# A change to a kernel

A Trainium2 kernel in raw Bass. Each change is traced through the code before it is run; then its result is given, and at the end why.

## The inputs

From the reference program:

~~~python
kernel_name = 'mk_gnn_ffn_d1_gnn_r8_8d9202'
~~~

The reference program's inputs, by name, type and shape:

~~~text
x: float32 [6250, 256]
src: int32 [206250]
dst: int32 [206250]
L0_gnn_W: float32 [256, 256]
L0_gnn_b: float32 [256]
L0_gnn_prelu_a: float32 [256]
L0_ffn_Wr: float32 [256, 8]
L0_ffn_br: float32 [8]
L0_ffn_W1: float32 [8, 256, 512]
L0_ffn_b1: float32 [8, 512]
L0_ffn_W2: float32 [8, 512, 256]
L0_ffn_b2: float32 [8, 256]
L0_ffn_gamma: float32 [256]
L0_ffn_beta: float32 [256]
~~~

## The kernel

This version passes the check below. Parts that the changes do not touch are left out, as marked.

~~~python
import itertools
from contextlib import ExitStack
import concourse.bass as bass
from concourse import mybir
ALU = mybir.AluOpType
ACT = mybir.ActivationFunctionType
AXX = mybir.AxisListType.X
F32 = mybir.dt.float32
F32R = mybir.dt.float32r
BF16 = mybir.dt.bfloat16
I32 = mybir.dt.int32
U32 = mybir.dt.uint32
ds = bass.ds
P = 128
LN_EPS = 1e-5
CAPACITY_FACTOR = 1.25
TOP_K = 2
# ... lines 18 to 24 left out
SG = GROUPS // STEPS
# ... lines 26 to 33 left out
def edge_columns(E):
    assert RANGE % (2 * SC) == 0
# ... lines 36 to 38 left out
def gnn_ffn_kernel(nc, a, out, E):
    x, src, dst, pairs = a["x"], a["src"], a["dst"], a["pairs"]
    N, D = out.shape
    NX, _, F = a["W1"].shape
    T = -(-N // P)
    REST = N - (T - 1) * P
    KD, KF = D // P, F // P
# ... lines 46 to 50 left out
    assert GROUPS == 1 << GROUP_BITS and NCUT * T <= 512
# ... lines 52 to 62 left out
    CAP = float(-(-N * CAPACITY_FACTOR // NX))
    GT = 3
    NG = (T - 1) // GT
# ... lines 66 to 70 left out
    assert COUNT_AT + GROUPS == T
    assert FIX_ENDS[-1] == HELD and FIX_ENDS[HELD - 1] < FIRST
    ROOT = float(D) ** 0.5
    WARM = (12, 12, 8)
    CF = TOP_K * KF
    assert T % 4 == 1 and T == NG * GT + 1 and NG % 2 == 0
    assert T * P << POS_BITS < 1 << 24 and COLS % SEGS == 0 and SEG <= 256 and SEGS * USED % SC == 0
    assert HSTEPS % 2 == 0 and STEPS % 2 == 0 and KEYS <= 512 and MID <= 256
    assert CUTS == (WINDOWS[0][0], WINDOWS[1][0], WINDOWS[0][1], WINDOWS[2][0], WINDOWS[1][1], WINDOWS[2][1]) and CUTS[0] == 0 and CUTS[-1] == GN
    x1_dram = nc.dram_tensor("x1_dram", (T * P, D), F32, kind="Internal").ap()
    h_table = nc.dram_tensor("h_table", (T * P, 2 * D), F32, kind="Internal").ap()
    with ExitStack() as ctx:
        def sb(name, shape, dt=F32):
            return ctx.enter_context(nc.sbuf_tensor(name, shape, dt))
        def sem(name):
            return ctx.enter_context(nc.semaphore(name))
        x_parts = [(0, 4), (4, 12), (12, 24), (24, 36), (36, T)]
        ident = sb("ident", [P, P])
# ... lines 89 to 95 left out
        dinv = sb("dinv", [P, T])
        eps = sb("eps", [P, 1])
        neg_half = sb("neg_half", [P, 1])
        bias_bc = sb("bias_bc", [P, D])
        slope_bc = sb("slope_bc", [P, D])
        gamma_bc = sb("gamma_bc", [P, D])
        beta_bc = sb("beta_bc", [P, D])
# ... lines 103 to 108 stand in the diff
        row_i = sb("row_i", [ROWS, 1], I32)
        row_g = sb("row_g", [ROWS, 1], I32)
        row_j = sb("row_j", [ROWS, 1], I32)
        row_key = sb("row_key", [ROWS, 1])
        row_is = sb("row_is", [ROWS, CPG])
        first_key = sb("first_key", [ROWS, T])
        unsorted = sb("unsorted", [P, 1])
# ... lines 116 to 155 left out
        route = sb("route", [1, 12, NX])
        route_ix = sb("route_ix", [1, 8], U32)
        zmean = sb("zmean", [P, KD])
        wts = sb("wts", [P, TOP_K])
        b1e = sb("b1e", [P, TOP_K, KF])
# ... lines 161 to 165 left out
        assert nc.sbuf_base <= TAB_AT, (nc.sbuf_base, TAB_AT)
        def tenants(at, end=REGION_END):
            place_at = [at]
            def take(name, shape, dt=F32):
# ... lines 170 to 174 left out
                assert place_at[0] <= end
# ... lines 176 to 228 left out
        x1f, zf, zb, x1b = (room(n, [P, 2, GT, D]) for n in ("x1f", "zf", "zb", "x1b"))
        pre = room("pre", [P, GT, D])
        res = room("res", [P, 2, D])
        b2e = room("b2e", [P, TOP_K, D])
        b2w = room("b2w", [P, D])
# ... lines 234 to 237 left out
        banks = [ctx.enter_context(nc.psum_tensor(f"bank{i}", [P, 512], F32)) for i in range(8)]
        h_ps, turn_ps, deg = banks[0:2], banks[2:4], banks[4]
        cum_ps, off_ps, flag_ps = banks[5], banks[6], banks[7]
        adj_ps, acc, zsum, rt_ps = banks[0:SG], banks[4:6], banks[6], banks[7]
# ... lines 242 to 251 left out
        weights_in = sem("weights_in")
# ... lines 253 to 319 left out
        dst_free = sem("dst_free")
        rows_in = [sem(f"rows_in{u}") for u in range(U)]
        loc_ready = sem("loc_ready")
        onehot_ready = sem("onehot_ready")
        slot_free = sem("slot_free")
        zsum_ready = sem("zsum_ready")
        rt = sem("rt")
# ... lines 327 to 333 stand in the diff
        x1_in = [sem(f"x1_in{k}") for k in range(2)]
        shift_ready = sem("shift_ready")
        z_made = sem("z_made")
        prep = sem("prep")
        z_turned = sem("z_turned")
        zh_kept = sem("zh_kept")
        zl_kept = sem("zl_kept")
        h1_made = sem("h1_made")
        g_made = sem("g_made")
        gl_made = sem("gl_made")
        y_made = sem("y_made")
        norm = sem("norm")
        pow_ready = sem("pow_ready")
        done = sem("done")
        res_stored = sem("res_stored")
# ... lines 349 to 359 stand in the diff
        def hold(eng, semaphore, value):
            eng.wait_ge(semaphore, value)
            eng.sem_inc(held, 1)
        def tile(buf, t):
            return buf[:, ds(t, 1), :].rearrange("p o d -> p (o d)")
        def high_part(t):
            return tab[:, t, 0:D]
# ... lines 367 to 370 left out
        def tab_made(eng):
            eng.wait_ge(lo_made, T - HELD)
            eng.wait_ge(lo_fixed, HELD)
        def is_dense(eng):
            eng.wait_ge(flag_ready, 1)
            return eng.value_load(flag[0:1, 0:1], min_val=0, max_val=EDGES + CPG * T * ROWS) == 0
        def by_runs(eng):
            eng.wait_ge(runs_flag_ready, 1)
            return eng.value_load(runs_flag[0:1, 0:1], min_val=0, max_val=EDGES + P * SEGS) == 0
        def block_edges(eng, d):
            return (eng.value_load(table[0:1, 0, ds(d, 1)], min_val=0, max_val=EDGES),
                    eng.value_load(table[0:1, 1, ds(d, 1)], min_val=1, max_val=MAXB),
# ... lines 383 to 396 stand in the diff
            sp.dma_start(dst_all[:, 0:COLS], dst[0:EDGES].rearrange("(p c) -> p c", p=P)).then_inc(edges_in, 16)
            with nc.allow_non_contiguous_dma(reason="the edge after each partition's last, once"):
                sp.dma_start(dst_all[:, COLS:COLS + 1], dst[COLS:COLS + EDGES].rearrange("(p c) -> p c", p=P)[:, 0:1]).then_inc(edges_in, 16)
            sp.dma_start(W[:, :, 1:D + 1], a["W"].rearrange("(k p) n -> p k n", p=P)).then_inc(w_in, 16)
# ... lines 401 to 406 stand in the diff
            with sp.If(is_dense(sp)):
                sp.wait_ge(acc_ready, T)
            with sp.Else():
                tab_made(sp)
                sp.dma_start(dst_gen[:, :], dst[0:EDGES].rearrange("(p c) -> p c", p=P)).then_inc(g_dst_in, 16)
                sp.dma_start(h_table.rearrange("(t p) d -> p t d", p=P), tab[:, :, :].bitcast(F32)).then_inc(h_stored, 16)
                sp.wait_ge(table_ready, 1)
                with sp.Fori(0, T) as d:
                    start, n, first = block_edges(sp, d)
                    with sp.Fori(0, n) as j:
                        b = first + j
                        at = nc.s_assert_within(start + j * BATCH, 0, EDGES, skip_runtime_bounds_check_because="a block's last batch starts before its last edge")
                        def edges(t, lo, hi):
                            return t[ds(at, BATCH)].rearrange("(p u) -> p u", u=U)[:, lo:hi]
                        for h, (lo, hi) in enumerate(PARTS):
                            sp.wait_ge(slot_free, b * U + hi)
                            sp.dma_start(src_ix[h][:, :], edges(src, lo, hi)).then_inc(src_in[h], 16)
# ... lines 424 to 430 stand in the diff
                sp.wait_ge(res_stored, t * 16 + 16)
                sp.sem_inc(res_free, 1)
            with sp.Fori(0, T // 2) as i:
                for k in range(2):
                    store(i * 2 + k, k, P)
            store(T - 1, 0, REST)
        @block.gpsimd
        def _(pool):
            g = nc.gpsimd
            pool.sem_inc(x1_out, 2)
            pool.sem_inc(prep, 2 * PREP)
            for buf, value in ((ident[:, :], 0.0), (eps[:, :], LN_EPS), (ones[:, :], 1.0), (W[:, :, 0:1], -1.0 / (D * ROOT))):
                g.memset(buf, value).then_inc(first_consts, 1)
            pool.wait_ge(first_consts, N_FIRST - 1)
            g.affine_select(out=ident[:, :], in_=ident[:, :], compare_op=ALU.not_equal, fill=1.0, base=0,
# ... lines 446 to 465 left out
            def load_tile(d, k):
                g.dma_start(xin[:, k, :], x[ds(d * P, P), :]).then_inc(tile_in[k], 16)
# ... lines 468 to 471 left out
            def add_bias(d):
                hold(pool, low_kept, d + 3)
                pool.wait_ge(epi, d * EPI + (EPI + 1))
                g.tensor_tensor(low_b[:, :], low[:, :], bias_bc[:, :], ALU.add).then_inc(low_biased, 1)
            def store_x1(d, k):
                hold(pool, epi, d * EPI + (2 * EPI + 4))
                g.dma_start(x1_dram[ds(d * P, P), :], x1[:, k, :]).then_inc(x1_stored[k], 16)
            def finish_x1(k, stored):
                hold(pool, x1_stored[k], stored)
                pool.sem_inc(x1_out, 1)
            def add_z(d, k, n):
                hold(pool, zsum_done, d + 2)
                pool.wait_ge(epi, d * EPI + 3 * EPI)
                g.tensor_tensor(zacc[0:n, :], zacc[0:n, :], zst[0:n, k, :], ALU.add).then_inc(zsum_done, 1)
            def load_x1():
                for k in range(2):
                    g.dma_start(x1f[:, k, :, :], x1_group(k, GT)).then_inc(x1_in[k], 16)
            with pool.If(is_dense(pool)):
                def load_edges(d, k):
                    hold(pool, raw_free, d + 1)
                    g.tensor_copy(edge_ix[k][:, :], starts[:, ds(d, 1)]).then_inc(edge_ix_ready, 1)
                    hold(pool, edge_ix_ready, d + 1)
# ... lines 494 to 498 left out
                def add_loop(d, k):
                    hold(pool, bank_kept, d * (STEPS * SG) + (STEPS * SG + SG))
                    own = adj[k][:, ds(d * P, P)]
                    g.tensor_tensor(own, own.bitcast(F32), ident[:, :], ALU.add).then_inc(loop_added, 1)
# ... lines 503 to 532 left out
                with pool.Fori(0, T // 2 - 2) as i:
# ... lines 534 to 539 left out
            with pool.Else():
# ... lines 541 to 545 left out
                def gathers(d, nodes):
                    load_tile(d, 0)
                    _, n, first = block_edges(pool, d)
                    with pool.Fori(0, n) as j:
                        b = first + j
                        for h, (lo, hi) in enumerate(PARTS):
                            pool.wait_ge(src_in[h], (b + 1) * 16)
                            for u in range(lo, hi):
                                hold(pool, slot_free, b * U + (u + 1))
# ... lines 555 to 562 left out
                with pool.Fori(0, T - 1) as d:
# ... lines 564 to 568 left out
            def bc(row, n):
                return row[:, :].rearrange("p (o d) -> p o d", o=1).to_broadcast([P, n, D])
            def prepare(gr, k, n, ahead):
                hold(pool, done, gr * (2 * GT) + 2 * GT)
                hold(pool, z_made, gr * GT + n)
                g.tensor_tensor(zb[:, k, 0:n, :], zf[:, k, 0:n, :], bc(b2w, n), ALU.add).then_inc(prep, 1)
                g.tensor_tensor(x1b[:, k, 0:n, :], x1f[:, k, 0:n, :], bc(beta_bc, n), ALU.add).then_inc(prep, 1)
                if ahead:
                    hold(pool, prep, gr * PREP + 3 * PREP)
                    g.dma_start(x1f[:, k, 0:ahead, :], x1_group(gr + 2, ahead)).then_inc(x1_in[k], 16)
# ... lines 579 to 588 stand in the diff
                    power(gr * GT + m)
                prepare(gr + 2, k, n, ahead)
            with pool.Fori(0, NG // 2 - 2) as i:
                for k in range(2):
                    powers_and_next(i * 2 + k, k, GT, GT)
            powers_and_next(NG - 4, 0, GT, 1)
            powers_and_next(NG - 3, 1, GT, 0)
            powers_and_next(NG - 2, 0, 1, 0)
            for t in range((NG - 1) * GT, T):
                power(t)
        @block.vector
        def _(dve):
# ... lines 601 to 611 left out
            dve.sem_inc(zl_kept, KD)
            dve.sem_inc(gl_made, 2)
            dve.sem_inc(norm, 2 * NORM)
            dve.sem_inc(done, 4 * GT)
            def x_stats(tiles):
                for t in tiles:
# ... lines 618 to 621 left out
            def x_variance(tiles):
                settled()
                for t in tiles:
# ... lines 625 to 629 left out
            step(v.scalar_tensor_tensor(out=mark[1][:, :], in0=dst_all[:, 0:COLS], scalar=float(1 << POS_BITS), in1=position[:, :],
                                        op0=ALU.mult, op1=ALU.add))
            dve.wait_ge(w_mean, 1)
            for k in range(KD):
                v.scalar_tensor_tensor(out=W[:, k, 1:D + 1], in0=cum_ps[:, 0:D], scalar=-1.0 / D, in1=W[:, k, 1:D + 1],
                                       op0=ALU.mult, op1=ALU.add).then_inc(w_centred, 1)
            dve.wait_ge(rise_made, 1)
            settled()
            step(v.scalar_tensor_tensor(out=mark[0][:, :], in0=rise[:, :], scalar=0.0, in1=mark[1][:, :], op0=ALU.is_gt, op1=ALU.mult))
# ... lines 639 to 645 left out
            v.tensor_scalar(over_run[:, :], runs[:, :, USED], 0.0, None, ALU.is_gt, ALU.add, accum_out=overfull[:, :]).then_inc(found, 1)
# ... lines 647 to 664 left out
            def one_hot(hot, numbers, values):
                n, c = hot.shape[1], hot.shape[2]
                return v.tensor_tensor(hot, numbers, values.rearrange("p (o c) -> p o c", o=1).to_broadcast([P, n, c]), ALU.is_equal)
            among = pro[0]
            with dve.If(by_runs(dve)):
                for c in range(RSTEPS):
# ... lines 671 to 679 left out
                    v.tensor_tensor(hot_run[k], hot_run[k], by_pair(2), ALU.mult).then_inc(ones_ready, 1)
                    if c:
                        x_stats(dve_tiles[c - 1:c])
            with dve.Else():
                pro[0] = among
                x_stats(dve_tiles[0:RSTEPS - 1])
                def degree_step(c, k):
                    dve.wait_ge(counted, c + 1)
                    one_hot(hot_src[:, k, :, :], iota_src[:, :, :], low7[:, ds(c * SC, SC)]).then_inc(ones_ready, 1)
                    one_hot(hot_blk[k], iota_src[:, 0:T, :], high[:, ds(c * SC, SC)]).then_inc(ones_ready, 1)
# ... lines 690 to 710 left out
            v.tensor_scalar(deg_loop[:, :], deg_sb[:, :], 1.0, None, ALU.add).then_inc(deg_kept, 1)
            def root_of(lo, hi):
                v.scalar_tensor_tensor(out=scale[:, lo:hi], in0=xmv[:, lo:hi, 1], scalar=LN_EPS, in1=deg_loop[:, lo:hi],
                                       op0=ALU.add, op1=ALU.mult).then_inc(root_in, 1)
# ... lines 715 to 721 left out
            v.tensor_scalar(first_key[:, :], block_key[:, :], row_key[:, :], None, ALU.add).then_inc(decoded, 1)
# ... lines 723 to 734 left out
            v.tensor_scalar(width[:, :, :], width[:, :, :], float(P), None, ALU.is_gt, ALU.add, accum_out=lost[:, :]).then_inc(lost_made, 1)
# ... lines 736 to 741 left out
            v.tensor_scalar(starts[:, :], pick[:, 0, :], 2.0, None, ALU.mult).then_inc(starts_ready, 1)
# ... lines 743 to 758 left out
            def low_of(t):
                dve.wait_ge(hi_made, t - HELD + 1)
                v.scalar_tensor_tensor(out=low_part(t), in0=h_ps[t % 2][:, 1:D + 1], scalar=scale[:, t:t + 1],
                                       in1=high_part(t).bitcast(F32), op0=ALU.mult, op1=ALU.subtract).then_inc(lo_made, 1)
            def fix_low(t):
                dve.wait_ge(hi_fixed, t + 1)
                v.scalar_tensor_tensor(out=low_part(t), in0=unscaled(t), scalar=scale[:, t:t + 1],
                                       in1=high_part(t).bitcast(F32), op0=ALU.mult, op1=ALU.subtract).then_inc(lo_fixed, 1)
            def last_tiles(between):
# ... lines 768 to 778 left out
                dve.wait_ge(weights_in, N_WEIGHTS)
            def x1_sum(d, k, alone):
# ... lines 781 to 784 left out
                v.scalar_tensor_tensor(out=agg[:, :], in0=acc[k][:, 0:D], scalar=dinv[:, ds(d, 1)], in1=low_b[:, :],
                                       op0=ALU.mult, op1=ALU.add).then_inc(epi, 1)
                x1_slope(e)
            def x1_slope(e):
                dve.wait_ge(epi, e + 1)
                v.scalar_tensor_tensor(out=neg[:, :], in0=agg[:, :], scalar=0.0, in1=slope_bc[:, :], op0=ALU.min, op1=ALU.mult).then_inc(epi, 1)
                dve.wait_ge(epi, e + 2)
                v.scalar_tensor_tensor(out=agg[:, :], in0=agg[:, :], scalar=0.0, in1=neg[:, :], op0=ALU.max, op1=ALU.add).then_inc(epi, 1)
            def x1_stats(d, k, alone, loaded):
# ... lines 794 to 797 left out
                v.tensor_tensor(x1[:, k, :], xin[:, k, :], agg[:, :], ALU.add).then_inc(epi, 1)
# ... lines 799 to 802 left out
            def x1_norm(d, k, alone):
                e = d * EPI + 2 * EPI
                hold(dve, sd2_made, d * 2 + 2)
                v.reciprocal(rstd[:, ds(d, 1)], sd[:, 0:1]).then_inc(epi, 1)
                dve.wait_ge(epi, e + 7)
                dve.wait_ge(zsum_done, d + (1 + alone))
                v.tensor_scalar(zst[:, k, :], x1[:, k, :], mvb[:, 0:1], rstd[:, ds(d, 1)], ALU.subtract, ALU.mult).then_inc(epi, 1)
            with dve.If(is_dense(dve)):
                def decode(b, k, loaded):
# ... lines 812 to 816 left out
                    v.scalar_tensor_tensor(out=place_row[:, :], in0=blk_i[:, :], scalar=float(-P), in1=source, op0=ALU.mult, op1=ALU.add).then_inc(decoded, 1)
                    v.scalar_tensor_tensor(out=wide[:, :], in0=target, scalar=float(T), in1=blk_i[:, :], op0=ALU.mult, op1=ALU.add).then_inc(decoded, 1)
                    dve.wait_ge(decoded, b * 4 + 4)
                    dve.sem_inc(raw_free, 1)
                    v.tensor_scalar(key_row[:, :], wide[:, :], first_key[:, ds(b, 1)], float(MID), ALU.add, ALU.min).then_inc(decoded, 1)
# ... lines 822 to 857 left out
                between = {}
# ... lines 859 to 879 left out
                v.scalar_tensor_tensor(out=neg[:, :], in0=acc[0][:, D:2 * D], scalar=dinv[:, T - 1:T], in1=bias_bc[:, :],
                                       op0=ALU.mult, op1=ALU.add).then_inc(last_low, 1)
                dve.wait_ge(last_low, 1)
                v.scalar_tensor_tensor(out=agg[:, :], in0=acc[0][:, 0:D], scalar=dinv[:, T - 1:T], in1=neg[:, :],
                                       op0=ALU.mult, op1=ALU.add).then_inc(epi, 1)
# ... lines 885 to 890 left out
                v.tensor_scalar(zst[:, 0, :], x1[:, 0, :], mvb[:, 0:1], rstd[:, T - 1:T], ALU.subtract, ALU.mult).then_inc(epi, 1)
                dve.wait_ge(sd2_made, (T - 1) * 2 + 2)
            with dve.Else():
# ... lines 894 to 896 left out
                v.tensor_copy(ident_r[:, :], ident[:, :]).then_inc(consts, 1)
# ... lines 898 to 929 left out
                gstep(v.scalar_tensor_tensor(out=span[:, 0:1], in0=span[:, 0:1], scalar=BIG, in1=span[:, 1:2], op0=ALU.add, op1=ALU.min))
# ... lines 931 to 933 left out
                gstep(v.tensor_scalar(over[:, :], batch_starts[:, :], span[:, 2:3], None, ALU.is_lt, ALU.add, accum_out=span[:, 3:4]))
                gsettled()
                gstep(v.tensor_scalar(span[:, 3:4], span[:, 3:4], 1.0, None, ALU.max))
                assert gs[0] == G_SPAN
# ... lines 938 to 942 left out
                with dve.Fori(0, T) as d:
                    _, n, first = block_edges(dve, d)
                    with dve.Fori(0, n) as j:
# ... lines 946 to 948 left out
                        v.tensor_scalar(dst_loc[:, :], dst_ix[:, :], block_node[:, ds(d, 1)], None, ALU.subtract).then_inc(loc_ready, 1)
# ... lines 950 to 958 left out
            v.scalar_tensor_tensor(out=shift[:, :], in0=mean[:, :], scalar=-1.0, in1=rstd[:, :], op0=ALU.mult, op1=ALU.mult).then_inc(shift_ready, 1)
            rs = [0]
            def rstep(ins):
                rs[0] += 1
                ins.then_inc(rt, 1)
            def rsettled():
                dve.wait_ge(rt, rs[0])
            def row(i, n=NX):
# ... lines 967 to 970 left out
            rstep(v.tensor_scalar(zmean[:, :], zsum[:, 0:KD], 1.0 / N, None, ALU.mult))
            dve.wait_ge(rt_pe, 1)
            rstep(v.scalar_tensor_tensor(out=row(0), in0=rt_ps[0:1, 0:NX], scalar=-1.0, in1=br[:, :], op0=ALU.mult, op1=ALU.subtract))
            rsettled()
            rstep(v.tensor_reduce(cell(0), row(0), AXX, ALU.min))
            assert rs[0] == ROUTE_EXP[0]
            dve.wait_ge(rt_act, 1)
            rstep(v.reciprocal(cell(2), cell(1)))
            rsettled()
            rstep(v.tensor_scalar(row(2), row(10), cell(2), float(N), ALU.mult, ALU.mult))
            rstep(v.tensor_scalar(row(1), row(10), cell(2), None, ALU.mult))
            rsettled()
            rstep(v.reciprocal(row(3), row(2)))
            rsettled()
            rstep(v.tensor_scalar(row(4), row(3), CAP, 1.0, ALU.mult, ALU.min))
            rsettled()
            rstep(v.scalar_tensor_tensor(out=row(5), in0=row(1), scalar=-1.0, in1=row(4), op0=ALU.mult, op1=ALU.mult))
            rsettled()
            rstep(v.tensor_reduce(cell(3), row(5), AXX, ALU.min))
            assert rs[0] == ROUTE_EXP[1]
            dve.wait_ge(rt_act, 2)
            rstep(v.max(row(7), row(6)))
            rsettled()
            rstep(v.max_index(route_ix[:, :], row(7), row(6)))
            assert rs[0] == ROUTE_IX
            rstep(v.reciprocal(cell(5), cell(4)))
            rsettled()
            rstep(v.tensor_scalar(row(9, TOP_K), row(7, TOP_K), cell(5), -1.0, ALU.mult, ALU.mult))
            assert rs[0] == ROUTE_EXP[2]
            dve.wait_ge(rt_act, 3)
            rstep(v.reciprocal(cell(7), cell(6)))
            rsettled()
            rstep(v.tensor_scalar(row(11, TOP_K), row(10, TOP_K), cell(7), None, ALU.mult))
            assert rs[0] == ROUTE_W
# ... lines 1005 to 1016 stand in the diff
                t = g * GT + m
                e = t * NORM + 2 * NORM
                dve.wait_ge(y_made, t + (2 * GT + 1))
                dve.wait_ge(prep, g * PREP + (2 * PREP + 1))
                dve.wait_ge(done, t * 2 + (2 * GT + 2))
                v.tensor_tensor(pre[:, m, :], y_ps[(k * GT + m) % 2][:, 0:D], zb[:, k, m, :], ALU.add).then_inc(norm, 1)
                hold(dve, norm, e + 1)
                v.bn_stats(stf[:, m, :], pre[:, m, :]).then_inc(norm, 1)
                hold(dve, norm, e + 2)
                v.bn_aggr(mvf[:, m, :], stf[:, m, :]).then_inc(norm, 1)
                dve.wait_ge(norm, e + 3)
                v.tensor_scalar(vare[:, ds(t, 1)], mvf[:, m, 1:2], LN_EPS, None, ALU.add).then_inc(norm, 1)
            def out_end(g, k, m):
                t = g * GT + m
                v.scalar_tensor_tensor(out=pre[:, m, :], in0=pre[:, m, :], scalar=mvf[:, m, 0:1], in1=gamma_bc[:, :],
                                       op0=ALU.subtract, op1=ALU.mult).then_inc(done, 1)
                dve.wait_ge(pow_ready, t + 1)
                dve.wait_ge(done, t * 2 + (4 * GT + 1))
                dve.wait_ge(prep, g * PREP + (2 * PREP + 2))
                dve.wait_ge(res_free, t + 1)
                v.scalar_tensor_tensor(out=res[:, (k * GT + m) % 2, :], in0=pre[:, m, :], scalar=rstdf[:, ds(t, 1)], in1=x1b[:, k, m, :],
                                       op0=ALU.mult, op1=ALU.add).then_inc(done, 1)
            def output(g, k, n):
                out_stats(g, k, 0)
                for m in range(1, n):
                    out_stats(g, k, m)
# ... lines 1043 to 1062 stand in the diff
                    split_g(i * 2 + (k + 1), 1 - k, GT * P)
                    split_z(i * 2 + (k + 2), k, GT * P)
                    output(i * 2 + k, k, GT)
            split_g(NG - 1, 1, GT * P)
            split_z(NG, 0, P)
            output(NG - 2, 0, GT)
            split_g(NG, 0, P)
            output(NG - 1, 1, GT)
            output(NG, 0, 1)
        @block.scalar
        def _(act):
# ... lines 1074 to 1076 left out
            act.sem_inc(zh_kept, KD)
# ... lines 1078 to 1101 left out
            def tile_step(t, then=None):
# ... lines 1103 to 1119 left out
                if t == KEY_AT:
                    act.wait_ge(iota_made, 3)
                    s.copy(iota_key[:, :, :], iota_wide[:, :].rearrange("p (n o) -> p n o", o=1).to_broadcast([P, KEYS, PAIR])).then_inc(key_made, 1)
# ... lines 1123 to 1126 left out
            def last_tiles(between):
                for t in range(SPLIT, T):
                    tile_step(t, between.get(t))
            def keep_low(d, k):
                act.wait_ge(acc_ready, d + 1)
                act.wait_ge(low_biased, d + 1)
                s.activation(low[:, :], acc[k][:, D:2 * D], ACT.Copy, scale=dinv[:, ds(d, 1)]).then_inc(low_kept, 1)
            def deviation(d):
                act.wait_ge(epi, d * EPI + (2 * EPI + 6))
                s.copy(mean[:, ds(d, 1)], mvb[:, 0:1]).then_inc(sd2_made, 1)
                s.activation(sd[:, 0:1], mvb[:, 1:2], ACT.Sqrt, bias=eps[:, :]).then_inc(sd2_made, 1)
            with act.If(is_dense(act)):
# ... lines 1139 to 1166 left out
                with act.Fori(0, (T - 5) // 2) as i:
# ... lines 1168 to 1177 left out
            with act.Else():
                last_tiles({})
                with act.Fori(0, T) as d:
                    keep_low(d, 0)
                    deviation(d)
            def exponents(i, out, in_, n, least, total_at):
                act.wait_ge(rt, ROUTE_EXP[i])
                s.activation(route[0:1, out, 0:n], route[0:1, in_, 0:n], ACT.Exp, bias=least, scale=-1.0,
                             accum_out=route[0:1, 8, total_at:total_at + 1]).then_inc(rt_act, 1)
            def normalise_again(g, k, n, loaded, first=0):
                act.wait_ge(x1_in[k], loaded)
                act.wait_ge(z_turned, g + 1)
                act.wait_ge(prep, g * PREP + PREP)
                for m in range(first, n):
                    t = g * GT + m
                    s.activation(zf[:, k, m, :], x1f[:, k, m, :], ACT.Identity, scale=rstd[:, ds(t, 1)], bias=shift[:, ds(t, 1)]).then_inc(z_made, 1)
            def keep_z(g, k, n):
                act.wait_ge(z_turned, g + 3)
                for q in range(KD):
                    s.copy(zTh[:, k, q, 0:n], zt_ps[q][:, 0:n]).then_inc(zh_kept, 1)
            def gelus(g, k, n, tiles):
                for c in tiles:
                    if c == 0:
                        act.wait_ge(y_made, g * GT + GT)
                    act.wait_ge(h1_made, g * CF + (c + 1))
                    bias = b1e[:, c // KF, c % KF:c % KF + 1]
                    s.activation(gh[:, k, c, 0:n], h1_ps[c % 4][:, 0:n], ACT.Gelu, bias=bias).then_inc(g_made, 1)
                    act.wait_ge(gl_made, g * CF + (c + 1))
                    s.activation(gf[:, c % 2, 0:n], h1_ps[c % 4][:, 0:n], ACT.Gelu, bias=bias).then_inc(g_made, 1)
            exponents(0, 10, 0, NX, route[0:1, 8, 0:1], 1)
            act.wait_ge(shift_ready, 1)
            normalise_again(0, 0, GT - 1, 16)
            exponents(1, 6, 5, NX, route[0:1, 8, 3:4], 4)
            normalise_again(0, 0, GT, 16, GT - 1)
            exponents(2, 10, 9, TOP_K, route[0:1, 9, 0:1], 6)
            s.activation(sd1[:, 0:1], eps[:, :], ACT.Gelu)
            keep_z(0, 0, GT * P)
            normalise_again(1, 1, GT, 16)
# ... lines 1216 to 1228 stand in the diff
                for k in range(2):
                    gelus(i * 2 + (k + 1), 1 - k, GT * P, range(half))
                    normalise_again(i * 2 + (k + 2), k, GT, i * 16 + 32)
                    gelus(i * 2 + (k + 1), 1 - k, GT * P, range(half, CF))
                    keep_z(i * 2 + (k + 2), k, GT * P)
            gelus(NG - 1, 1, GT * P, range(half))
            normalise_again(NG, 0, 1, (NG // 2 + 1) * 16)
            gelus(NG - 1, 1, GT * P, range(half, CF))
            keep_z(NG, 0, P)
            gelus(NG, 0, P, range(CF))
        @block.tensor
        def _(pe):
            mm = nc.tensor.matmul
# ... lines 1242 to 1249 left out
            for q in range(KD):
                last = mm(cum_ps[:, 0:D], ones[:, :], W[:, q, 1:D + 1], start=(q == 0), stop=(q == KD - 1))
            last.then_inc(w_mean, 1)
            def turn_x(t):
# ... lines 1254 to 1258 left out
                for q in range(KD):
                    last = nc.tensor.transpose(turn_ps[t % 2][:, q * P:(q + 1) * P], xs[:, t, q * P:(q + 1) * P], ident[:, :])
                last.then_inc(x_turned, 1)
            def make_h(t):
# ... lines 1263 to 1267 left out
                for q in range(KD):
                    last = mm(h_ps[t % 2][:, 0:D + 1], xT[t % 4][:, q * P:(q + 1) * P], W[:, q, :], start=(q == 0), stop=(q == KD - 1))
                last.then_inc(h_made, 1)
            def tiles(lo, hi):
# ... lines 1272 to 1277 left out
            pe.wait_ge(w_centred, KD)
            tiles(0, 5)
            pe.wait_ge(unsorted_ready, 1)
            pe.wait_ge(found, 1)
            mm(flag_ps[0:1, 8:9], unsorted[:, :], ones[:, 0:1], start=True, stop=False)
            mm(flag_ps[0:1, 8:9], overfull[:, :], ones[:, 0:1], start=False, stop=True).then_inc(runs_checked, 1)
            tiles(5, 7)
            with pe.If(by_runs(pe)):
                for c in range(RSTEPS):
                    k = c % 2
                    pe.wait_ge(ones_ready, c * 2 + 2)
                    for q in range(SC):
                        last = mm(deg[:, 0:T], hot_src[:, k, :, q], hot_run[k][:, q // PAIR, :, q % PAIR],
                                  start=(c == 0 and q == 0), stop=True, skip_group_check=True)
                    last.then_inc(counted, 1)
                    if c < RSTEPS - 1:
                        tiles(7 + c, 8 + c)
                pe.wait_ge(counted, RSTEPS + 2)
            with pe.Else():
                pe.wait_ge(consts, N_CONSTS)
                mm(deg[:, 0:T], zero[:, :], zero[:, 0:T], start=True, stop=True)
                def count(c, k):
                    pe.wait_ge(ones_ready, c * 2 + 2)
                    for q in range(SC):
                        last = mm(deg[:, 0:T], hot_src[:, k, :, q], hot_blk[k][:, :, q], start=False, stop=True, skip_group_check=True)
                    last.then_inc(counted, 1)
                with pe.Fori(0, HSTEPS // 2) as i:
# ... lines 1305 to 1307 left out
                tiles(7, 6 + RSTEPS)
# ... lines 1309 to 1312 left out
            mm(cum_ps[0:T, 0:ROWS], deg_sb[:, :], ones[:, 0:ROWS], start=True, stop=True).then_inc(cum_made, 1)
            tiles(at, at + 1)
            pe.wait_ge(total_kept, 1)
            mm(off_ps[0:ROWS, 0:NCUT * T], total[:, :], before[:, :, :].rearrange("p i t -> p (i t)"), start=True, stop=True)
            for i in range(NCUT):
                last = mm(off_ps[0:ROWS, i * T:(i + 1) * T], below[:, i, :], deg_sb[:, :], start=False, stop=True, skip_group_check=True)
            last.then_inc(off_made, 1)
            tiles(at + 1, at + 4)
            pe.wait_ge(lost_made, 1)
            mm(flag_ps[0:1, 0:1], unsorted[:, :], ones[:, 0:1], start=True, stop=False)
# ... lines 1323 to 1328 stand in the diff
            pe.wait_ge(flag_ready, 1)
            with pe.If(is_dense(pe)):
                def turn_edges(b, first=False):
                    pe.wait_ge(decoded, b * 4 + 5)
                    if not first:
                        pe.wait_ge(turned_kept, b)
                    for i, row in enumerate((place_row, key_row)):
                        last = mm(edge_ps[:, i * ROWS:(i + 1) * ROWS], row[:, :], order[:, :], start=True, stop=True)
                    last.then_inc(edges_turned, 1)
                def count_edges(b, s):
                    kk = s % 2
                    pe.wait_ge(hot_ready, b * ((1 + CPG) * STEPS) + (1 + CPG) * (s + 1))
                    for g in range(SG):
                        pe.wait_ge(bank_kept, b * (STEPS * SG) + (s * SG + g + 1))
                        for j, (lo, hi) in enumerate(WIN):
                            last = mm(adj_ps[g][:, lo:hi], hot_src[:, kk, :, j * SG + g], hot_win[kk][j][:, g // PAIR, :, g % PAIR],
                                      start=(j == 0), stop=True, skip_group_check=True)
                        last.then_inc(bank_ready, 1)
                def count_first(i):
# ... lines 1348 to 1351 left out
                    for j, (lo, hi) in enumerate(WIN):
                        last = mm(first_ps[i % 3][:, lo:hi], hot_src[:, s % 2, :, j * SG + g], hot_win[s % 2][j][:, g // PAIR, :, g % PAIR],
                                  start=(j == 0), stop=True, skip_group_check=True)
                    last.then_inc(bank_ready, 1)
                def add_rows(k, lo, hi):
                    for q in range(lo, hi):
                        last = mm(acc[k][:, :], adj[k][:, q * P:(q + 1) * P], tab[:, q, :], start=(q == 0), stop=(q == T - 1), skip_group_check=True)
# ... lines 1359 to 1377 left out
                for t in range(SPLIT, T):
                    tiles(t, t + 1)
# ... lines 1380 to 1385 left out
                with pe.Fori(0, T // 2 - 1) as i:
# ... lines 1387 to 1389 left out
                window(T - 1, 0, False, False)
                stay_warm(WARM[0])
                pe.wait_ge(zsum_done, T + 1)
                mm(zsum[:, 0:KD], zero[:, :], zero[:, 0:KD], start=True, stop=True, skip_group_check=True)
                for q in range(KD):
                    mm(zsum[:, q:q + 1], zacc[:, q * P:(q + 1) * P], ones[:, 0:1], start=False, stop=True, skip_group_check=True)
                pe.wait_ge(epi, (T + 2) * EPI)
# ... lines 1397 to 1402 stand in the diff
                pe.wait_ge(consts, N_CONSTS + 1)
                pe.wait_ge(g_pro, G_LIM)
                for k in range(2):
                    last = nc.tensor.transpose(lim_ps[k][0:T, 0:P], lim[:, k, :], ident[:, :])
                last.then_inc(lim_turned, 1)
                pe.wait_ge(g_pro, G_SPAN)
                for k, (col, mat) in enumerate(((0, ident[0:T, 0:T]), (3, ident[0:T, 0:T]), (3, before[:, 0, :]))):
                    last = mm(table_ps[k], span[:, col:col + 1], mat, start=True, stop=True)
                last.then_inc(table_made, 1)
                pe.wait_ge(table_ready, 1)
                with pe.Fori(0, T) as d:
# ... lines 1414 to 1416 left out
                    mm(acc[0][:, :], ident_r[:, :], tile(tab, d), start=True, stop=True)
                    with pe.Fori(0, n) as j:
                        b = first + j
                        for u in range(U):
                            pe.wait_ge(onehot_ready, b * U + (u + 1 + U))
                            pe.wait_ge(rows_in[u], (b + 1) * 16)
                            mm(acc[0][:, :], onehot[:, u, :], rows[:, u, :], start=False, stop=True, skip_group_check=True).then_inc(slot_free, 1)
                    pe.wait_ge(slot_free, (first + n + 1) * U)
                    pe.sem_inc(acc_ready, 1)
                pe.wait_ge(zsum_done, T + 2)
# ... lines 1427 to 1436 stand in the diff
                pe.wait_ge(zl_kept, g * KD + KD)
                for m in range(n):
                    for q in range(KD):
                        last = nc.tensor.transpose(zt_ps[q][:, m * P:(m + 1) * P], zf[:, k, m, q * P:(q + 1) * P], ident[:, :])
                last.then_inc(z_turned, 1)
            def hidden(g, k, n):
                pe.wait_ge(zl_kept, g * KD + 2 * KD)
                for e in range(TOP_K):
                    pe.wait_ge(w_split, e + 1)
                    for f in range(KF):
                        c = e * KF + f
                        pe.wait_ge(g_made, g * (2 * CF) + (2 * c + 2))
                        terms = [(W1h, z, q) for q in range(KD) for z in (zTh, zTl)] + [(W1l, zTh, q) for q in range(KD)]
                        for i, (w, z, q) in enumerate(terms):
                            if f == 0 and i == 2 * KD:
                                pe.wait_ge(rt, ROUTE_WTS + 1 + e)
# ... lines 1453 to 1476 stand in the diff
                    output(i * 2 + k, k, GT)
            hidden(NG - 1, 1, GT * P)
            turn_z(NG, 0, 1)
            output(NG - 2, 0, GT)
            hidden(NG, 0, P)
            output(NG - 1, 1, GT)
            output(NG, 0, 1)
INPUTS = {"x": "x", "src": "src", "dst": "dst", "L0_gnn_W": "W", "L0_gnn_b": "b", "L0_gnn_prelu_a": "prelu_a",
          "L0_ffn_Wr": "Wr", "L0_ffn_br": "br", "L0_ffn_W1": "W1", "L0_ffn_b1": "b1", "L0_ffn_W2": "W2",
          "L0_ffn_b2": "b2", "L0_ffn_gamma": "gamma", "L0_ffn_beta": "beta"}
# ... lines 1487 to 1512 left out
~~~

## The check

Each version is built for the chip and then run in the instruction-level simulator with its race detector on. The run must end, and the outputs must be finite and agree with the reference within bounds. A version can fail by a data race, a semaphore race, a deadlock, NaN or inf, wrong values, a read of memory that it has not written, or a refusal by the build. The simulator fills memory that was never written with NaN and refuses most reads of bytes that still belong to an earlier tile.

## Change 1, to the kernel above

~~~diff
--- before.py
+++ after.py
@@ -103,6 +103,7 @@
         W = sb("W", [P, KD, D + 1])
         Wr = sb("Wr", [P, KD, NX])
         br = sb("br", [1, NX])
+        b1_rows = sb("b1_rows", [NX * KF, P])
         below = sb("below", [P, NCUT, ROWS])
         before = sb("before", [T, NCUT, T])
         block_key = sb("block_key", [ROWS, T])
@@ -327,7 +328,10 @@
         rt_pe = sem("rt_pe")
         rt_act = sem("rt_act")
         w1_in = [sem(f"w1_in{k}") for k in range(TOP_K)]
-        b1_in = [sem(f"b1_in{k}") for k in range(TOP_K)]
+        b1_turned = sem("b1_turned")
+        b1_ready = sem("b1_ready")
+        b2_in = [sem(f"b2_in{k}") for k in range(TOP_K)]
+        x1b_first = sem("x1b_first")
         w2_in = [sem(f"w2_in{k}") for k in range(TOP_K)]
         last_low = sem("last_low")
         w_split = sem("w_split")
@@ -349,11 +353,11 @@
         res_free = sem("res_free")
         N_FIRST = 5
         N_CONSTS = 10 + NCUT
-        N_WEIGHTS = 16 * 6
+        N_WEIGHTS = 16 * 7
         EPI = 8
         NORM = 4
         PREP = 2
-        ROUTE_IX, ROUTE_W, ROUTE_WTS, ROUTE_W1, ROUTE_END = 12, 16, 17, 19, 23
+        ROUTE_IX, ROUTE_W, ROUTE_WTS, ROUTE_W1, ROUTE_B2, ROUTE_END = 12, 16, 17, 19, 21, 23
         ROUTE_EXP = (3, 10, 14)
         G_LIM, G_SPAN = 9, 15
         block = ctx.enter_context(nc.Block())
@@ -383,14 +387,14 @@
                     eng.value_load(table[0:1, 2, ds(d, 1)], min_val=0, max_val=MAXB * T))
         def x1_group(g, n):
             return x1_dram[ds(g * (GT * P), n * P), :].rearrange("(t p) d -> p t d", p=P)
-        def load_expert(eng, k):
+        def load_W1(eng, k):
             eng.wait_ge(rt, ROUTE_IX)
             e = eng.value_load(route_ix[0:1, k:k + 1], min_val=0, max_val=NX - 1)
             eng.dma_start(W1e[:, k, :, :], a["W1"][ds(e, 1), :, :].rearrange("e (k p) f -> p (e k) f", p=P)).then_inc(w1_in[k], 16)
-            with nc.allow_non_contiguous_dma(reason="512 biases, once"):
-                eng.dma_start(b1e[:, k, :], a["b1"][ds(e, 1), :].rearrange("e (k p) -> p (e k)", p=P)).then_inc(b1_in[k], 16)
+            return e
+        def load_W2(eng, k, e):
+            eng.dma_start(b2e[:, k, :], a["b2"][ds(e, 1), :].to_broadcast([P, D])).then_inc(b2_in[k], 16)
             eng.dma_start(W2e[:, k, :, :], a["W2"][ds(e, 1), :, :].rearrange("e (k p) d -> p (e k) d", p=P)).then_inc(w2_in[k], 16)
-            eng.dma_start(b2e[:, k, :], a["b2"][ds(e, 1), :].to_broadcast([P, D])).then_inc(w2_in[k], 16)
         @block.sync
         def _(sp):
             sp.sem_inc(res_free, 2)
@@ -401,6 +405,7 @@
             for i, (lo, hi) in enumerate(x_parts):
                 sp.dma_start(xs[:, lo:hi, :], x[lo * P:hi * P, :].rearrange("(t p) d -> p t d", p=P)).then_inc(x_in[i], 16)
             sp.dma_start(Wr[:, :, :], a["Wr"].rearrange("(k p) n -> p k n", p=P)).then_inc(weights_in, 16)
+            sp.dma_start(b1_rows[:, :], a["b1"].rearrange("e (k p) -> (e k) p", p=P)).then_inc(weights_in, 16)
             sp.dma_start(br[:, :], a["br"].rearrange("(o n) -> o n", o=1)).then_inc(weights_in, 16)
             for buf, name in ((bias_bc, "b"), (slope_bc, "prelu_a"), (gamma_bc, "gamma"), (beta_bc, "beta")):
                 sp.dma_start(buf[:, :], a[name].rearrange("(o n) -> o n", o=1).to_broadcast([P, D])).then_inc(weights_in, 16)
@@ -424,7 +429,9 @@
                             if h == 0:
                                 sp.wait_ge(dst_free, b + 1)
                                 sp.dma_start(dst_ix[:, :], edges(dst, 0, U)).then_inc(dst_in, 16)
-            load_expert(sp, 0)
+            e = load_W1(sp, 0)
+            sp.wait_ge(w1_in[1], 16)
+            load_W2(sp, 0, e)
             def store(t, kk, n):
                 sp.wait_ge(done, t * 2 + (2 * GT * 2 + 2))
                 sp.dma_start(out[ds(t * P, n), :], res[0:n, kk, :]).then_inc(res_stored, 16)
@@ -579,10 +586,15 @@
             def power(t):
                 hold(pool, norm, t * NORM + 3 * NORM)
                 g.tensor_tensor(rstdf[:, ds(t, 1)], vare[:, ds(t, 1)], neg_half[:, :], ALU.pow).then_inc(pow_ready, 1)
-            load_expert(pool, 1)
+            e = load_W1(pool, 1)
             pool.wait_ge(x1_out, T + 2)
-            pool.wait_ge(rt, ROUTE_END)
-            prepare(0, 0, GT, GT)
+            pool.wait_ge(x1b_first, 1)
+            hold(pool, z_made, GT)
+            g.dma_start(x1f[:, 0, :, :], x1_group(2, GT)).then_inc(x1_in[0], 16)
+            load_W2(pool, 1, e)
+            pool.wait_ge(rt, ROUTE_B2)
+            g.tensor_tensor(zb[:, 0, :, :], zf[:, 0, :, :], bc(b2w, GT), ALU.add).then_inc(prep, PREP)
+            hold(pool, gl_made, 2 + 2 * CF)
             prepare(1, 1, GT, GT)
             def powers_and_next(gr, k, n, ahead):
                 for m in range(GT):
@@ -1005,12 +1017,16 @@
             dve.wait_ge(rt_pe, 2)
             rstep(v.tensor_copy(wts[:, :], rt_ps[:, 64:64 + TOP_K]))
             rsettled()
+            dve.wait_ge(b1_turned, 1)
+            for k in range(TOP_K):
+                e = dve.value_load(route_ix[0:1, k:k + 1], min_val=0, max_val=NX - 1)
+                v.tensor_copy(b1e[:, k, :], rt_ps[:, ds(e * KF + P, KF)]).then_inc(b1_ready, 1)
             def split_z(g, k, n):
                 for q in range(KD):
                     dve.wait_ge(zh_kept, g * KD + (KD + q + 1))
                     v.tensor_tensor(zTl[:, k, q, 0:n], zt_ps[q][:, 0:n], zTh[:, k, q, 0:n].bitcast(F32), ALU.subtract).then_inc(zl_kept, 1)
-            def split_g(g, k, n):
-                for c in range(CF):
+            def split_g(g, k, n, tiles=range(CF)):
+                for c in tiles:
                     dve.wait_ge(g_made, g * (2 * CF) + (2 * c + 10))
                     v.tensor_tensor(gl[:, k, c, 0:n], gf[:, c % 2, 0:n], gh[:, k, c, 0:n].bitcast(F32), ALU.subtract).then_inc(gl_made, 1)
             def out_stats(g, k, m):
@@ -1043,20 +1059,28 @@
                     out_end(g, k, m - 1)
                 out_end(g, k, n - 1)
             split_z(0, 0, GT * P)
+            dve.wait_ge(x1_in[0], 16)
+            beta_b = beta_bc[:, :].rearrange("p (o d) -> p o d", o=1).to_broadcast([P, GT, D])
+            v.tensor_tensor(x1b[:, 0, :, :], x1f[:, 0, :, :], beta_b, ALU.add).then_inc(x1b_first, 1)
             for k in range(TOP_K):
                 dve.wait_ge(w_split, k + 1)
                 rstep(v.tensor_tensor(W1l[:, k, :, :], W1e[:, k, :, :], W1h[:, k, :, :].bitcast(F32), ALU.subtract))
             assert rs[0] == ROUTE_W1 and TOP_K == 2
+            split_g(0, 0, GT * P, range(2))
             split_z(1, 1, GT * P)
-            split_g(0, 0, GT * P)
+            for k in range(TOP_K):
+                dve.wait_ge(b2_in[k], 16)
+            rstep(v.tensor_scalar(b2w[:, :], b2e[:, 0, :], wts[:, 0:1], None, ALU.mult))
+            rsettled()
+            rstep(v.scalar_tensor_tensor(out=b2w[:, :], in0=b2e[:, 1, :], scalar=wts[:, 1:2], in1=b2w[:, :],
+                                         op0=ALU.mult, op1=ALU.add))
+            assert rs[0] == ROUTE_B2
+            split_g(0, 0, GT * P, range(2, CF))
             for k in range(TOP_K):
                 dve.wait_ge(w_split, TOP_K + k + 1)
                 rstep(v.scalar_tensor_tensor(out=W2l[:, k, :, :], in0=W2e[:, k, :, :], scalar=wts[:, k:k + 1],
                                              in1=W2h[:, k, :, :].bitcast(F32), op0=ALU.mult, op1=ALU.subtract))
-            rstep(v.tensor_scalar(b2w[:, :], b2e[:, 0, :], wts[:, 0:1], None, ALU.mult))
-            rsettled()
-            rstep(v.scalar_tensor_tensor(out=b2w[:, :], in0=b2e[:, 1, :], scalar=wts[:, 1:2], in1=b2w[:, :],
-                                         op0=ALU.mult, op1=ALU.add))
+            dve.wait_ge(x1b_first, 1)
             assert rs[0] == ROUTE_END
             with dve.Fori(0, NG // 2 - 1) as i:
                 for k in range(2):
@@ -1216,13 +1240,13 @@
             for k in range(TOP_K):
                 act.wait_ge(w1_in[k], 16)
                 s.copy(W1h[:, k, :, :], W1e[:, k, :, :]).then_inc(w_split, 1)
+            act.wait_ge(b1_ready, TOP_K)
+            gelus(0, 0, GT * P, range(2))
             keep_z(1, 1, GT * P)
-            for k in range(TOP_K):
-                act.wait_ge(b1_in[k], 16)
-            gelus(0, 0, GT * P, range(CF))
+            gelus(0, 0, GT * P, range(2, CF))
             act.wait_ge(rt, ROUTE_WTS)
             for k in range(TOP_K):
-                act.wait_ge(w2_in[k], 2 * 16)
+                act.wait_ge(w2_in[k], 16)
                 s.activation(W2h[:, k, :, :], W2e[:, k, :, :], ACT.Copy, scale=wts[:, k:k + 1]).then_inc(w_split, 1)
             half = CF // 2
             with act.Fori(0, NG // 2 - 1) as i:
@@ -1323,6 +1347,11 @@
             mm(flag_ps[0:1, 0:1], lost[:, :], ones[0:ROWS, 0:1], start=False, stop=True).then_inc(flag_made, 1)
             tiles(at + 4, SPLIT)
             pe.wait_ge(weights_in, N_WEIGHTS)
+            def logits():
+                pe.wait_ge(rt, 1)
+                for q in range(KD):
+                    last = mm(rt_ps[0:1, 0:NX], zmean[:, q:q + 1], Wr[:, q, :], start=(q == 0), stop=(q == KD - 1))
+                last.then_inc(rt_pe, 1)
             def stay_warm(n):
                 for _ in range(n):
                     mm(banks[2][:, :], hot_src[:, 0, :, 0], hot_key[:, 0, 0:512], start=True, stop=True)
@@ -1397,6 +1426,8 @@
                 for q in range(KD):
                     last = mm(zsum[:, q:q + 1], zst[0:REST, 0, q * P:(q + 1) * P], ones[0:REST, 0:1], start=False, stop=True, skip_group_check=True)
                 last.then_inc(zsum_ready, 1)
+                logits()
+                stay_warm(WARM[1])
             with pe.Else():
                 tiles(SPLIT, T)
                 tab_made(pe)
@@ -1427,10 +1458,7 @@
                 for q in range(KD):
                     last = mm(zsum[:, q:q + 1], zacc[:, q * P:(q + 1) * P], ones[:, 0:1], start=True, stop=True)
                 last.then_inc(zsum_ready, 1)
-            pe.wait_ge(rt, 1)
-            for q in range(KD):
-                last = mm(rt_ps[0:1, 0:NX], zmean[:, q:q + 1], Wr[:, q, :], start=(q == 0), stop=(q == KD - 1))
-            last.then_inc(rt_pe, 1)
+                logits()
             def turn_z(g, k, n):
                 pe.wait_ge(z_made, g * GT + n)
                 pe.wait_ge(zh_kept, g * KD + KD)
@@ -1453,24 +1481,31 @@
                             last = mm(h1_ps[c % 4][:, 0:n], w[:, e, q, f * P:(f + 1) * P], z[:, k, q, 0:n],
                                       start=(i == 0), stop=(i == len(terms) - 1))
                         last.then_inc(h1_made, 1)
-            def output(g, k, n):
+            def output(g, k, n, between=None):
                 pe.wait_ge(rt, ROUTE_END)
                 pe.wait_ge(gl_made, g * CF + (CF + 2))
                 for m in range(n):
+                    if m == 1 and between:
+                        between()
                     pe.wait_ge(norm, (g * GT + m) * NORM + 1)
                     terms = [(x_, w, c) for c in range(CF) for x_, w in ((gh, W2h), (gh, W2l), (gl, W2h))]
                     for i, (x_, w, c) in enumerate(terms):
                         last = mm(y_ps[(k * GT + m) % 2][:, 0:D], x_[:, k, c, m * P:(m + 1) * P], w[:, c // KF, c % KF, :],
                                   start=(i == 0), stop=(i == len(terms) - 1))
                     last.then_inc(y_made, 1)
-            stay_warm(WARM[1])
+            nc.tensor.transpose(rt_ps[:, P:P + NX * KF], b1_rows[:, :], ident[0:NX * KF, 0:NX * KF]).then_inc(b1_turned, 1)
             turn_z(0, 0, GT)
             pe.wait_ge(rt, ROUTE_W)
             mm(rt_ps[:, 64:64 + TOP_K], ones[0:1, :], route[0:1, 11, 0:TOP_K], start=True, stop=True).then_inc(rt_pe, 1)
             turn_z(1, 1, GT)
             stay_warm(WARM[2])
             hidden(0, 0, GT * P)
-            with pe.Fori(0, NG // 2 - 1) as i:
+            hidden(1, 1, GT * P)
+            output(0, 0, GT, lambda: turn_z(2, 0, GT))
+            hidden(2, 0, GT * P)
+            turn_z(3, 1, GT)
+            output(1, 1, GT)
+            with pe.Fori(1, NG // 2 - 1) as i:
                 for k in range(2):
                     hidden(i * 2 + (k + 1), 1 - k, GT * P)
                     turn_z(i * 2 + (k + 2), k, GT)
~~~

### Trace

1. Hunks in order.
 - `b1_rows` [NX*KF, P] is added.
 - Semaphores `b1_turned`, `b1_ready`, `b2_in[k]` and `x1b_first` replace `b1_in`.
 - `N_WEIGHTS` becomes 112, and `ROUTE_B2` = 21 is new.
 - `load_expert` splits into `load_W1` and `load_W2`. The sync queue also loads `b1_rows`.
 - GpSimd's first `prepare` is split up. `x1f[0]` reloads earlier, `zb[0]` waits for 21, and `prepare(1)` waits on `gl_made`.
 - Vector copies `b1e` out of `rt_ps`, makes `x1b[0]`, splits `split_g(0)` and moves the `b2w` work forward.
 - Scalar reorders `gelus(0)` around `keep_z(1)`, and `w2_in` falls to 16.
 - PE gets `logits()`, a bias transpose into `rt_ps` and a peeled first loop trip, with `turn_z(2)` inside `output(0)`.

2. Weights count. The `weights_in` DMAs are Wr, b1_rows, br and four broadcasts: 7 × 16 = 112. PE waits `N_WEIGHTS` before its branch, so `b1_rows` has landed before the transpose. The transpose of [NX*KF, P] gives [P, NX*KF] at columns 128 onward. Column e*KF+k holds b1[e, k*P+p], and `ds(e * KF + P, KF)` reads exactly those. The output is fp32 PSUM read by Vector into SBUF, which is legal. `b1_rows` takes 512 bytes per partition.

3. Does Vector read `route_ix` early? `ROUTE_IX` is 12 and `rsettled()` has waited for 17, so no. `b1_turned` comes from PE work that precedes the `ROUTE_W` wait, so no cycle arises.

4. Does the transpose meet the Vector read of the logits in bank 7? `logits()` ends with `rt_pe` 1, then Vector reads `rt_ps[0:1, 0:NX]`. The transpose writes `rt_ps[:, P:P + NX * KF]` with no wait on that read. The columns are disjoint, so no byte is shared and the logits keep their values. The bank and quadrant are shared, and the Trainium skill's PSUM page says a TensorE write at the same time as a Vector read there collides. In the dense branch `stay_warm(WARM[1])` puts 12 matmuls of 512 columns into bank 2 first. PE is in order, so at about 215 ns each this is some 2.6 µs, far longer than one tiny Vector read. In the other branch nothing lies between. No semaphore orders the pair, and time keeps it apart in the dense branch only. This remains an open risk.

5. The later `mm(rt_ps[:, 64:...])` has start=True. By the PSUM page it clears bits, not data, so the bias columns survive. It waits `ROUTE_W` = 16, after the logits read. Vector reads the biases after `rt_pe` 2 and `b1_turned`. Could `hidden(0)` reuse bank 7 before that read? The bank lists of `h1_ps` and `y_ps` are left out. `hidden` waits `zl_kept` for `split_z(0)`, which follows the bias copies in Vector's FIFO. This is closed.

6. Route counts: 17, then two W1l steps make 19, two `b2w` steps make 21 and two W2l steps make 23. All asserts match. `b2w`'s second step waits for 20 through `rsettled()`. Both `b2_in[k]` are waited for before `b2e` is read, and `w2_in` now has one DMA each, matching 16.

7. `x1f[0]` reload. Vector reads it after `x1_in[0]` 16 and increments `x1b_first`. GpSimd reissues only after `x1b_first` and `z_made` 3, which covers both Scalar normalisations. The second 16 therefore cannot stand in for the first, and the old bytes are no longer read.

8. `prep` starts at 4. The single `zb` instruction takes it to 6. `normalise_again(2)` wants 2*2+2 = 6, so `zf[0]` is overwritten only after `zb` read it. Group 0's statistics want 5, its end wants 6, and Vector itself waits on `x1b_first`. `prepare(1)` takes it to 8, as `normalise_again(3)` and its own reload want.

9. Can `hold(pool, gl_made, 2 + 2 * CF)` block? "512 biases" over two experts gives CF = 4, so the target is 10: 2 initial plus the splits of groups 0 and 1. `split_g(1)` is Vector's first loop work. It needs `gelus(1)`, whose first gate is `y_made` 6. Scalar's interposed `normalise_again(2)` needs `prep` 6 and `x1_in[0]` 32, both supplied before this hold. No cycle.

10. Early order. Scalar does `gelus(0)` for c = 0 and 1, then `keep_z(1)`. PE has issued `turn_z(1)` before `hidden(0)`, and `hidden(0)` needs rt 18 and 19, both before Vector's `split_g`. Vector's tiles 0 and 1 want `g_made` 10 and 12, given by those two gelus, before `split_z(1)` wants `keep_z(1)`. The remaining tiles proceed normally.

11. PE's peeled trip. `output(0)` m=0 needs rt 23, `gl_made` 6 and `norm` 1 against an initial 8. Then `turn_z(2)` needs `z_made` 9, `zh_kept` 6 and `zl_kept` 6, none of which depends on later outputs. m=1 wants `norm` 5. m=2 wants 9, which Vector gives in `output(0)` after `split_z(2)`, and that transpose is already issued. `hidden(2)`, `turn_z(3)` and `output(1)` follow, and the loop resumes at i = 1 with groups 2 to 4. The last trip and tail are unchanged.

12. `x1b[0]` is now written before `ROUTE_END`, possibly while `stay_warm(WARM[2])` still reads `hot_src` and `hot_key`. Whether these share bytes lies in the omitted placement lines. All aggregation readers ended before `zsum_ready`, so only this overlap stays undecided. `zb` waits for rt 21, after `hidden(0)` and therefore after that warming.

13. Weighing: values, counts and progress hold. The riskiest new access is the bias transpose beside the logits read in bank 7. It has disjoint columns and 12 intervening matmuls in the dense branch, but no semaphore. The forecast is a pass, with a bank-level race the leading alternative.

Verdict before the run: it passes the check (chance of passing: 60 in 100).

### Result

The version failed with a data race.

~~~text
PsumBankConflict: PSUM bank conflict (core 0): PE WRITE(bank7) and the earlier DVE READ(bank7) both use PSUM bank 7, partitions 0-31, and nothing orders them: the earlier instruction is DVE instruction #1557 and engine PE is only synchronized with DVE instructions through #1556.
Prior Instruction I-2445 : DVE TensorScalarPtr wait:S[rt_pe]>=1 out=[dt.float32@route_set:[[96, 1], [1, 8]]] in=[dt.float32@bank7_set:[[512, 1], [1, 8]], -1, dt.float32@br_set:[[8, 1], [1, 8]]] op0=AluOpType.mult reverse0=False op1=AluOpType.subtract reverse1=False apply_transpose=False is_tensor_scalar_addr=False is_scalar_tensor_tensor=True is_tensor_tensor_scan=False negate_second_output=False  update:S[rt]++1
Current Instruction I-6046 :  PE Matmult out=[dt.float32@bank7_set+128:[[512, 128], [1, 32]]] in=[dt.float32@ident_set:[[128, 32], [1, 32]], dt.float32@b1_rows_set:[[128, 32], [1, 128]]] start_tensor_calc=True stop_tensor_calc=True is_transpose=True tile_size=(32, 128) tile_position=(0, 0)  update:S[b1_turned]++1
~~~

## Trying a fix

Step 4 found this fault: the prior DVE read of bank7 is the logits step that fills `row(0)`, the second `rt` increment; PE's `b1_turned` transpose writes at column 128 after having waited only for `rt` 1. PE must wait for `rt` 2 before it in both branches.

~~~diff
--- before.py
+++ after.py
@@ -1494,4 +1494,5 @@
                                   start=(i == 0), stop=(i == len(terms) - 1))
                     last.then_inc(y_made, 1)
+            pe.wait_ge(rt, 2)
             nc.tensor.transpose(rt_ps[:, P:P + NX * KF], b1_rows[:, :], ident[0:NX * KF, 0:NX * KF]).then_inc(b1_turned, 1)
             turn_z(0, 0, GT)
~~~

The second `rt` increment completes the bank 7 read, so the transpose follows it. Vector's step needs only `rt_pe` 1, already issued by `logits()`, so no cycle arises, and the third increment comes after `rsettled()` has waited for 2. No count or space changes. The remaining risk is a hidden conflict, chiefly the earlier `x1b` write beside the warming reads, whose placement is left out. A pass is more likely than not. Chance of passing: 73 in 100.

The patched version passed the check.

The pass confirms that waiting for `rt` 2 cures the fault: the logits read is complete before the bias transpose starts. The simulator reported no further conflict, which includes the `x1b` risk in the forecast; the patched version was not run on a chip. It gives up only the overlap of the transpose with that read and keeps the rest of the change.

## Why change 1 failed

The rule is the PSUM page's: accesses by two engines to one bank and quadrant need ordering, even in disjoint columns. Before the change, PE's next write to `rt_ps` after the logits came behind the `ROUTE_W` wait, which covers their read. On a chip the collision is real only if the accesses coincide. `stay_warm(WARM[1])` probably separates them in the dense branch; nothing does in the other.

The trace in hindsight. Step 4 found the exact pair and wrote "No semaphore orders the pair, and time keeps it apart in the dense branch only". It left that as "an open risk", and step 13 set it below a pass. The assumption was that 12 intervening matmuls could stand in for an ordering.

Step 9 has a false number: "CF = 4". The 512 biases are for one expert, as the old DMA loads one row per call. The message's 32 columns for NX*KF and 8 for NX give KF = 4, so CF = 8. The `gl_made` target is 18, not 10, and step 11's `gl_made` 6 should be 10. The progress argument survives, since those splits still add up.

Step 12 also overstates one order: `rt` 21 follows `split_g(0, 0, GT * P, range(2))`, which needs only the first two tiles of `hidden(0)`, not all of it. Those tiles already come after the warming, so its conclusion stands.

To carry over. When an access is added to a PSUM bank that another engine also reads or writes, find the wait that orders the two accesses, by bank and quadrant; two reads count as well. Intervening matmuls or disjoint columns are not an ordering.
